# A change to a kernel

A Trainium2 kernel in raw Bass. Each change is traced through the code before it is run; then its result is given, and at the end why.

## The inputs

The reference program's inputs, by name, type and shape:

~~~text
L0_attn_x: float32 [4, 1024, 256]
L0_attn_W_theta: float32 [64, 256]
L0_attn_W_phi: float32 [64, 256]
L0_attn_W_g: float32 [256, 256]
L0_ffn_ln1_w: float32 [256]
L0_ffn_ln2_w: float32 [256]
L0_ffn_wqkv: float32 [384, 256]
L0_ffn_wo: float32 [256, 256]
L0_ffn_gate_w: float32 [8, 256]
L0_ffn_w13: float32 [8, 1024, 256]
L0_ffn_w2: float32 [8, 256, 512]
~~~

## The kernel

This version passes the check below. Parts that the changes do not touch are left out, as marked.

~~~python
# ... lines 1 to 3 stand in the diff
import concourse.bass as bass
from concourse import mybir
F32 = mybir.dt.float32
BF16 = mybir.dt.bfloat16
I32 = mybir.dt.int32
U32 = mybir.dt.uint32
ALU = mybir.AluOpType
ACT = mybir.ActivationFunctionType
AX = mybir.AxisListType
P = 128
NBATCH, SEQ, D = 4, 1024, 256
KD = D // P
TPB = SEQ // P
NTILE = NBATCH * TPB
LATENT = 64
NH, NKV, HD = 16, 4, 16
GRP = NH // NKV
QK = (NH + NKV) * HD
QKV = (NH + 2 * NKV) * HD
NE, TOPK, FFN = 8, 2, 512
KF = FFN // P
EPS = 1e-5
CH = 512
QR = SEQ // CH
# ... lines 28 to 30 left out
KPARTS = (3, 2, 1)
# ... lines 32 to 35 left out
NSTACK = 3
GROUPS = ((0,), (1,), (2,), (3,))
RW = D + 2
NOWHERE = 1 << 20
PAD_BLOCKS = 4
# ... lines 41 to 51 stand in the diff
NLEFT = max(LEFT) // P
assert all(n in (0, NLEFT * P) for n in LEFT)
MOST = 16
# ... lines 55 to 60 stand in the diff
        return [(jj, hh, 1, CH, (jj + 1) * P) for jj in range(TPR) for hh in range(GRP)]
    units = []
# ... lines 63 to 77 left out
HALF = TPB // 2
def gram_steps(b):
# ... lines 80 to 86 stand in the diff
    return [("scatter", gi, s, c) for s in range(TOPK) for c in range(len(GROUPS[gi]) * TPB)]
LATENCY, COLD, FIRST_ROWS = 0.05, 0.1, 4.0
DRAIN = {"PE": 0.15, "DVE": 0.08, "ACT": 0.11, "POOL": 0.04, "SP": 0.1}
# ... lines 90 to 105 left out
def work_of(step):
    stage, *at = step
    if stage == "gram":
        took = ("PE", 0.865 * TPB / gram_steps(at[0]))
# ... lines 110 to 118 left out
    if stage in ("score", "pv"):
        b, g, r, kt = at[:4]
        w = CH - max(kt * P - r * CH, 0)
        if stage == "score":
            n = heads_in(r, kt)[0]
            return ("PE", n * w / 2400 + 0.01), ("ACT", 0.06 + n * w / 1200)
# ... lines 125 to 133 stand in the diff
           "blockT", "up", "gatedT", "down")
WARM, WINDOW, WARM_TOOK, WARM_FROM = 0.8, 3.4, 0.22, 5.0
SPACING = 3.5
AHEAD = {"DVE": 1.7, "ACT": 1.9}
def plan():
    orders, steps, place = {e: [] for e in ENGINES}, [], {}
# ... lines 140 to 160 left out
        stage, b, i = step
        first = HALF // 2 if stage == "hT" else HALF
        return [(stage, b, i - 1)] if i == first else []
    def needs(step):
# ... lines 165 to 210 left out
        if stage in ("k_mm", "q1_mm", "q2_mm"):
# ... lines 212 to 281 left out
        if stage in ("rank", "wexp"):
# ... lines 283 to 307 left out
            return [scatter_steps(gi)[-1]] + [("blockT", b - NBLK), ("label", b - NBLK)] * (b >= NBLK)
# ... lines 309 to 312 left out
        if stage == "up":
            return [("blockT", b), ("fold", KD - 1, NE - 1), ("route", WORK[b][0], sum(route_steps(WORK[b][0])) - 1)] + gated_free(b) + (
                [("stage_even", b), ("stage_odd", b)] if b >= STAGED else [])
# ... lines 316 to 326 stand in the diff
        for i, step in enumerate(steps):
            yield first + (last - first) * i / max(len(steps) - 1, 1), step
    KTS = sum((r + 1) * TPR for r in range(QR))
    WHOLE = NKV * KTS
    def project(b):
        steps = [(0, ("load_x", b))]
        for half in range(2):
# ... lines 334 to 340 left out
        for half in range(2):
# ... lines 342 to 346 left out
    def close(b):
        steps = [("gate_h", b)] + [("xhat", b, j) for j in range(TPB)]
# ... lines 349 to 355 left out
    def sent(gi):
        steps = []
        for step in scatter_steps(gi):
# ... lines 359 to 373 left out
    def maxima():
        for n, (b, g) in enumerate(HEAD_GROUPS):
            steps = [s for r in range(QR) for s in [("max", b, g, r, u) for u in range(len(max_units(r)))] + [("maxT", b, g, r)]]
# ... lines 377 to 379 left out
    def stacks():
        for n, (b, g) in enumerate(HEAD_GROUPS):
            yield from spread_over((n - 1) * KTS - 6, (n - 1) * KTS, [("stack", b, g, c, qp) for c in range(QR) for qp in range(len(KPARTS))])
# ... lines 383 to 389 stand in the diff
    END = NBATCH * WHOLE
    streams = [(iter([(-1000.0, ("weights",))]), False), (iter([(-1000.0, ("pair",))]), False), (iter([(0.0, ("gate_wo",))]), False), (scores(), False), (((pv_at[s] + 1, s) for s in pvs), False), (masks(), False), (maxima(), False),
               (stacks(), False), (((pv_at["pv", *chunk_at(m), last_kt[m % QR]] + 2, ("pack", *chunk_at(m))) for m in range(NBATCH * NKV * QR)), False),
# ... lines 393 to 401 left out
    for stage in ("recip", "recip_store", "spread", "norm"):
        streams.append((iter([((b * KD + k + 1) * 2 * KTS + 3, (stage, b, k)) for b in range(NBATCH) for k in range(KD)]), False))
    for gi, g in enumerate(GROUPS):
        at = (g[-1] + 1) * WHOLE
# ... lines 406 to 415 left out
        at = (b + 1) * WHOLE
# ... lines 417 to 425 left out
        at = min(range(RING - n + 1), key=lambda i: max(empty[i:i + n]))
# ... lines 427 to 458 left out
        for engine in ENGINES:
# ... lines 460 to 499 left out
        for engine, pick in picks.items():
            if best is None or pick[1] < best[1][1]:
                best = engine, pick
        engine, (_, start, n, due, step, i) = best
# ... lines 504 to 537 left out
        if in_ring and engine in ("DVE", "ACT") and all(e not in ("DVE", "ACT") for e, _ in chain[i + 1:]):
# ... lines 539 to 545 left out
        self.engine, self.sem, self.passed = engine, sem, {}
    def wait_ge(self, name, n):
        if n > self.passed.get(name, 0):
            self.passed[name] = n
            self.engine.wait_ge(self.sem[name], n)
def slot(name, depth, m, parts=1):
    return f"{name}{m % depth}", 16 * parts * (m // depth + 1)
def mega_kernel(nc, x, wtheta, wphi, wgT, ln1, ln2, wqkvT, wo, woT, gateT, w13T, w2T,
                rope_q, rope_k, eye, tri, ids, out):
    with ExitStack() as ctx:
        orders, steps, place = plan()
        nth, last = {}, {}
        for step in steps:
            last[step[0]] = nth[step] = last.get(step[0], 0) + 1
        def sb(name, shape, dt=F32):
            return ctx.enter_context(nc.sbuf_tensor(name, shape, dt))[:]
        def carve(mem, sizes):
            at, views = 0, []
            for n in sizes:
                views.append(mem[:, at:at + n])
                at += n
            assert at <= mem.shape[1], (at, mem.shape)
            return views
        def grid(view, a):
            return view.rearrange("p (a b) -> p a b", a=a)
        w13_mem = sb("w13_mem", [P, KD * NE * 2 * FFN])
        w2_mem = sb("w2_mem", [P, NE * KF * D])
# ... lines 573 to 588 left out
        w13_s = w13_mem.rearrange("p (k n) -> p k n", k=KD)
        stack_n = (GRP + 1) * SEQ
        stack_mem = sb("stack_mem", [P, NSTACK * stack_n // 2])
        stack = [stack_mem.bitcast(BF16)[:, i * stack_n:(i + 1) * stack_n].rearrange("p (r h t) -> p r h t", r=QR, h=GRP + 1)
                 for i in range(NSTACK)]
        probs_mem = sb("probs_mem", [P, 2 * GRP * CH])
# ... lines 595 to 601 stand in the diff
        wo_s = sb("wo_s", [P, KD * (NE + D)]).rearrange("p (k n) -> p k n", k=KD)
        wo_in = attnT[:, 0, 0:KD * D].rearrange("p (k n) -> p k n", k=KD)
# ... lines 604 to 606 left out
        ident = sb("ident", [P, P])
# ... lines 608 to 610 left out
        before = sb("before", [P, P], BF16)
# ... lines 612 to 624 left out
        iota = sb("iota", [P, 32])
        iota128 = sb("iota128", [P, MOST + 1])
# ... lines 627 to 634 stand in the diff
        iota_left = sb("iota_left", [P, NLEFT])
        left_of = sb("left_of", [P, LAST * 3 * NE]).rearrange("p (g a e) -> p g a e", g=LAST, a=3)
        wt_f, wp_f = sets[1][0:LATENT, 0:D], sets[1][0:LATENT, D:2 * D]
        blocks = [sb(f"block{i}", [P, RW]) for i in range(NBLK)]
        blockT = [grid(sb(f"blockT{i}", [P, KD * P]), KD) for i in range(2)]
        gated = [sb(f"gated{i}", [P, FFN]) for i in range(2)]
        gatedT = [sb(f"gatedT{i}", [P, FFN]) for i in range(2)]
        def gated_of(w):
            return gated[w % 2] if w < STAGED else (gated + gatedT)[w % NGATED]
# ... lines 644 to 651 stand in the diff
        assert max(NB) * (NE - 1) <= 4 * n8
        routing = [carve(route_mem, route_sizes)] * len(GROUPS)
# ... lines 654 to 674 left out
        turn, free = {}, {}
        for step in steps:
# ... lines 677 to 686 left out
        rows = [nc.dram_tensor(f"routed{i}", [n * P + (LEFT + [0])[i + 1], RW], F32, kind="Internal").ap() for i, n in enumerate(NB)]
# ... lines 688 to 690 left out
        out_rows = out.rearrange("b n d -> (b n) d")
# ... lines 692 to 695 left out
        names = ["load_eye", "load_latent", "load_wg", "load_wqkv", "load_rope", "load_tri", "load_ids", "load_ln2", "load_wo", "load_gate",
                 "x_half0", "x_half1", "x1_store", "x1_load", "set", "ids", "carry_load", *[f"stack{i}_{c}" for i in range(NSTACK) for c in range(QR)],
                 "pair_mm", "xnT_mm", "gram_mm", "square_mm", "x1_mm", "hT_mm", "v_mm", "k_mm", "q1_mm", "q2_mm", "max_mm", "maxT_mm",
                 "score_mm", "pv_mm", "wo_mm", "gate_wo_mm", "rank_mm", "blockT_mm", "up_mm", "gatedT_mm", "down_mm",
                 "pair_out", "xnT_out", "gram_out", "square_out", "hT_out", "v_out", "split_hi", "split_mid", "exp", "pv_out", "gate_wo", "gate_h",
# ... lines 701 to 707 stand in the diff
        sem = {n: ctx.enter_context(nc.semaphore(n)) for n in names}
        def buffer_loaded(q, b, g, r):
            n = b * NKV + g
            for c in range(r + 1):
                q.wait_ge(f"stack{n % NSTACK}_{c}", 16 * 2 * len(KPARTS) * (n // NSTACK + 1))
# ... lines 713 to 729 left out
        def routed(gi, part):
            n = sum(sum(route_steps(i)) for i in range(gi))
            first, second, third = route_steps(gi)
# ... lines 733 to 735 left out
        def _(e):
            q = Queue(e, sem)
            def load_x(b):
                for i in range(2):
                    half = slice(i * TPB // 2, (i + 1) * TPB // 2)
# ... lines 741 to 768 left out
            for step in orders["SP"]:
# ... lines 770 to 811 left out
                elif stage == "pack":
                    b, g, r = at
                    m = chunk(b, g, r)
                    k, row = divmod(g * GRP * HD, P)
# ... lines 816 to 848 left out
                elif stage == "fill":
                    i, = at
                    m = nth[step] - 1
                    to = rows[LAST].rearrange("(n p) c -> p n c", p=P)[:, i * PAD_BLOCKS:min((i + 1) * PAD_BLOCKS, NB[LAST])]
# ... lines 853 to 865 left out
                elif stage == "w2":
# ... lines 867 to 869 left out
                    q.wait_ge(*slot("w2_load", 4, m - 4))
                    e.dma_start(w2_mem[:, ex * KF * D:(ex + 1) * KF * D].rearrange("p (k n) -> p k n", k=KF),
                                w2T[:, ex, :].rearrange("(k p) n -> p k n", p=P)).then_inc(sem[f"w2_load{m % 4}"], 16)
                elif stage == "fetch":
# ... lines 874 to 878 left out
                    if w >= NBLK:
# ... lines 880 to 886 stand in the diff
            q = Queue(e, sem)
            made = 0
            def setting():
                nonlocal made
                q.wait_ge("set", made)
                made += 1
            setting()
            e.memset(pad, 0.0).then_inc(sem["set"], 1)
            setting()
            e.memset(pad.bitcast(I32)[:, D:D + 1], NOWHERE).then_inc(sem["set"], 1)
            setting()
            e.memset(v1[:, :, :, :, HD:HD + 1], 1.0).then_inc(sem["set"], 1)
            for s in stack:
                setting()
                e.memset(s[STACK:STACK + NMAX, :, GRP, :], 1.0).then_inc(sem["set"], 1)
            setting()
            q.wait_ge("load_ids", 16)
            e.tensor_copy(hrow.bitcast(I32)[:, :, D], ids_s[:, 0:TPB]).then_inc(sem["set"], 1)
            setting()
            e.iota(iota, pattern=[[1, 32]], base=0, channel_multiplier=0, allow_small_or_imprecise_dtypes=True).then_inc(sem["set"], 1)
            setting()
            e.iota(iota128, pattern=[[P, MOST + 1]], base=0, channel_multiplier=0, allow_small_or_imprecise_dtypes=True).then_inc(sem["set"], 1)
            setting()
            e.memset(onesf, 1.0).then_inc(sem["set"], 1)
            setting()
# ... lines 912 to 917 stand in the diff
            e.memset(resets.rearrange("p (e t) -> p e t", e=NE)[:, :, 0:1], 0.0).then_inc(sem["set"], 1)
            for step in orders["POOL"]:
# ... lines 920 to 942 left out
                                    channel_multiplier=-1).then_inc(sem["mask"], 1)
# ... lines 944 to 951 left out
                    e.tensor_tensor(x1_late[:, j], x1_late[:, j], hrow[:, j, 0:D], ALU.add).then_inc(sem["base"], 1)
# ... lines 953 to 956 left out
                elif stage == "scatter":
# ... lines 958 to 971 left out
                    e.indirect_dma_start(rows[gi], bass.IndirectOffsetOnAxis(ap=places(gi)[0][s].bitcast(I32)[:, c:c + 1], axis=0),
                                         source, None).then_inc(sem[f"scatter{m % 6}"], 16)
# ... lines 974 to 992 stand in the diff
            for step in orders["ACT"]:
                stage, *at = step
                if stage == "pair":
                    q.wait_ge("pair_mm", 1)
                    e.activation(pairT, grid(turn[step][0], KD), ACT.Copy, scale=float(D) ** -0.5).then_inc(sem["pair_out"], 1)
# ... lines 998 to 1036 left out
                    e.activation(attnT.bitcast(BF16)[:, 0, j * D:(j + 1) * D], hrow[:, j, 0:D], ACT.Square, accum_out=sumsq[:, j:j + 1]).then_inc(sem["square_sum"], 1)
# ... lines 1038 to 1096 left out
                elif stage == "up" and at[1] == 0:
                    w, _ = at
                    q.wait_ge("up_mm", nth[step])
                    if w < STAGED:
                        q.wait_ge("gatedT_mm", w - 1)
                    elif w - NGATED >= STAGED:
                        q.wait_ge("down_mm", w - NGATED + 1)
                    else:
                        q.wait_ge("gatedT_mm" if w % NGATED < 2 else "down_mm", STAGED - (w % 2 == STAGED % 2))
# ... lines 1106 to 1124 stand in the diff
            made = {}
            def in_chain(name):
                q.wait_ge(name, made.get(name, 0))
                made[name] = made.get(name, 0) + 1
# ... lines 1129 to 1189 left out
            def route(gi):
                batches = GROUPS[gi]
                nt, nb = len(batches) * TPB, NB[gi]
                e1, e2, pos, tot, run_, wts, wk, small, jm, lpos, blk = routing[gi]
                lg = logits[:, gi % 2 * TPB:gi % 2 * TPB + nt]
                e1v, e2v, posv, totv, runv = (v.rearrange("p (e t) -> p t e", e=NE) for v in (e1, e2, pos, tot, run_))
# ... lines 1196 to 1202 left out
                def by_expert(v):
                    return v.unsqueeze(1).broadcast_to([P, nt, NE])
# ... lines 1205 to 1238 left out
                e.tensor_scalar(w2c, d, 1.0, 2.0, ALU.add, ALU.mult).then_inc(sem[n], 1)
# ... lines 1240 to 1245 left out
                yield
                q.wait_ge("rank_out", 2 * (gi + 1))
# ... lines 1248 to 1254 stand in the diff
                in_chain(n)
                e.tensor_tensor(run_, run_, tot, ALU.subtract).then_inc(sem[n], 1)
                yield
                in_chain(n)
                e.tensor_tensor(pos, pos, run_, ALU.add).then_inc(sem[n], 1)
                yield
                if gi:
                    old_first, old_end, old_n = (left_of[:, gi - 1, a] for a in range(3))
                    in_chain(n)
                    e.tensor_tensor(cnt, cnt, old_n, ALU.add).then_inc(sem[n], 1)
                    yield
# ... lines 1266 to 1276 stand in the diff
                yield
                in_chain(n)
                e.tensor_tensor_scan(endb, onesf[:, 0:NE], nblk, 0.0, ALU.mult, ALU.add).then_inc(sem[n], 1)
                yield
                in_chain(n)
                e.tensor_tensor(startb, endb, nblk, ALU.subtract).then_inc(sem[n], 1)
                yield
                if gi == LAST:
                    in_chain(n)
# ... lines 1286 to 1292 stand in the diff
                    in_chain(n)
                    e.tensor_scalar(taken, startb, -1.0, float(NB[gi]), ALU.mult, ALU.add).then_inc(sem[n], 1)
                    yield
                    in_chain(n)
                    e.scalar_tensor_tensor(taken, taken, 0.0, nblk, ALU.max, ALU.min).then_inc(sem[n], 1)
                    yield
                    in_chain(n)
                    e.tensor_scalar(taken, taken, float(P), None, ALU.mult).then_inc(sem[n], 1)
# ... lines 1301 to 1305 left out
                    e.tensor_tensor(number, cnt, taken, ALU.subtract).then_inc(sem[n], 1)
                    yield
                    in_chain(n)
                    e.tensor_tensor_scan(end, onesf[:, 0:NE], number, 0.0, ALU.mult, ALU.add).then_inc(sem[n], 1)
                    yield
                    in_chain(n)
                    e.tensor_tensor(first, end, number, ALU.subtract).then_inc(sem[n], 1)
                    yield
# ... lines 1314 to 1334 stand in the diff
                in_chain(n)
                e.tensor_tensor(e2, e2, pos, ALU.mult).then_inc(sem[n], 1)
                yield
                in_chain(n)
                e.tensor_reduce(q1, e1v, AX.X, ALU.add).then_inc(sem[n], 1)
                yield
                in_chain(n)
                e.tensor_reduce(q2, e2v, AX.X, ALU.add).then_inc(sem[n], 1)
# ... lines 1343 to 1349 left out
                if gi:
                    def of_left(v):
                        return v.unsqueeze(1).broadcast_to([P, NLEFT, NE])
                    m1, m2, m3 = (grid(v[:, 0:NLEFT * NE], NLEFT) for v in (e1, e2, tot))
                    rows_i = iota_left.unsqueeze(2).broadcast_to([P, NLEFT, NE])
# ... lines 1355 to 1358 left out
                    e.tensor_tensor(m2, rows_i, of_left(old_end), ALU.is_ge).then_inc(sem[n], 1)
                    yield
                    in_chain(n)
                    e.tensor_tensor(step_of, begin, old_first, ALU.subtract).then_inc(sem[n], 1)
                    yield
                    in_chain(n)
                    e.tensor_tensor(m1, m1, m2, ALU.subtract).then_inc(sem[n], 1)
                    yield
# ... lines 1367 to 1391 stand in the diff
                    yield
                    in_chain(n)
                    e.tensor_tensor(moved, moved, iota_left, ALU.add).then_inc(sem[n], 1)
                    yield
# ... lines 1396 to 1401 stand in the diff
                                ).then_inc(sem[n], 1)
                yield
                in_chain(n)
                e.tensor_reduce(acc, ended, AX.X, ALU.add).then_inc(sem[n], 1)
                yield
# ... lines 1407 to 1412 stand in the diff
                    chains[make, key] = make(*key)
                next(chains[make, key])
            for step in orders["DVE"]:
                stage, *at = step
                if stage == "prepare":
                    q.wait_ge("load_eye", 16)
                    e.tensor_copy(identb, ident).then_inc(sem["const"], 1)
# ... lines 1420 to 1444 left out
                elif stage == "x1":
                    b, i = at
                    to = x1[b % 2][:, 2 * i:2 * i + 2]
# ... lines 1448 to 1462 left out
                elif stage == "k_mm":
                    b, c = at
                    cols, n, bk = slice(c * CH, (c + 1) * CH), split_unit(b, c, 0), turn[step][0]
# ... lines 1466 to 1472 left out
                elif stage == "q2_mm":
                    b, c = at
                    cols, n = slice(c * CH, (c + 1) * CH), split_unit(b, c, 0)
                    first, second = turn["q1_mm", b, c][0], turn[step][0]
# ... lines 1477 to 1524 left out
                elif stage == "wo":
                    b, j = at
                    t = b * TPB + j
                    row = hgate[:, j, 0:NE + D]
# ... lines 1529 to 1552 left out
                elif stage == "rank":
                    gi, = at
                    bk, n8 = turn[step][0], len(GROUPS[gi]) * TPB * NE
# ... lines 1556 to 1570 left out
                    e.tensor_copy(blockT[w % 2], grid(turn[step][0][:, 0:KD * P], KD)).then_inc(sem["blockT_out"], 1)
                elif stage == "up":
                    w, half = at
                    if half == 0:
                        q.wait_ge("tanh", w + 1)
                        q.wait_ge("up_mm", nth[step])
                        e.scalar_tensor_tensor(gated_of(w), gated_of(w), 1.0, turn[step][0], ALU.add, ALU.mult).then_inc(sem["gated"], 1)
                    else:
                        q.wait_ge("up_mm", nth[step])
                        q.wait_ge("gated", 2 * w + 1)
                        e.tensor_tensor(gated_of(w), turn[step][0], gated_of(w), ALU.mult).then_inc(sem["gated"], 1)
# ... lines 1582 to 1588 stand in the diff
                    w, = at
                    gi, c = WORK[w]
# ... lines 1591 to 1600 stand in the diff
            offset = {}
            for step in orders["PE"]:
                stage, *at = step
                if step in turn:
                    bk, emptied_at = turn[step]
# ... lines 1606 to 1623 left out
                elif stage == "gram":
                    b, i = at
                    to = gram_parts(b)
# ... lines 1627 to 1630 left out
                elif stage == "square":
                    b, second = at
# ... lines 1633 to 1685 left out
                elif stage == "max":
# ... lines 1687 to 1693 left out
                    for c in range(nh):
# ... lines 1695 to 1697 left out
                        to = bk[:, CH:CH + w] if r else bk[:, c * pitch:c * pitch + w]
# ... lines 1699 to 1752 left out
                elif stage == "up":
                    w, half = at
                    gi, c = WORK[w]
                    q.wait_ge("blockT_out", w + 1)
# ... lines 1757 to 1788 stand in the diff
def rope_tables():
    inv_freq = (np.float32(1.0) / np.power(np.float32(THETA), np.arange(0, HD, 2, dtype=np.float32) / np.float32(HD))).astype(np.float32)
# ... lines 1791 to 1821 left out
~~~

## The check

Each version is built for the chip and then run in the instruction-level simulator with its race detector on. The run must end, and the outputs must be finite and agree with the reference within bounds. A version can fail by a data race, a semaphore race, a deadlock, NaN or inf, wrong values, a read of memory that it has not written, or a refusal by the build. The simulator fills memory that was never written with NaN and refuses most reads of bytes that still belong to an earlier tile. The race detector takes semaphore waits and drains, with what follows from them, as order. Queue order serves between TensorE's matmuls and transposes, except in the row-tile case below; on another engine it does not order a compute instruction's write after an earlier compute instruction's read, whatever the distance. It also counts as data races, when nothing orders them, two engines on one PSUM bank and 32-partition quadrant, reads included; two matmuls from different row tiles of one tiling mode into one bank and quadrant; and two Pool instructions in which different Q7 cores both read or both write the same 16 partitions, the cores being counted from each operand's start partition. A wait on an engine's compute instruction covers its earlier compute instructions. Most reads of SBUF or PSUM bytes last written under another tensor's name are refused, padding included.

## Change 1, to the kernel above

~~~diff
--- before.py
+++ after.py
@@ -1,3 +1,4 @@
+import itertools
 from collections import deque
 from contextlib import ExitStack
 import numpy as np
@@ -41,11 +42,12 @@
 NBLK, NYOUT, NLABEL = 4, 3, 8
 NSLOT, NGATED = 4, 4
 LAST = len(GROUPS) - 1
+HB = P // 2
 def split_rows():
     blocks, left = [], [0]
     for gi, g in enumerate(GROUPS):
         n = left[-1] + TOPK * len(g) * SEQ
-        blocks.append((n + NE * (P - 1)) // P if gi == LAST else -(-(n - NE * (P - 1)) // P))
+        blocks.append(-(-((n + NE * (HB - 1)) // HB) // 2) if gi == LAST else -(-(n - NE * (P - 1)) // P))
         left.append(n - blocks[-1] * P)
     return blocks, left[:-1]
 NB, LEFT = split_rows()
@@ -55,6 +57,10 @@
 assert all(LEFT[gi] + len(g) * SEQ <= MOST * P for gi, g in enumerate(GROUPS))
 WORK = [(gi, c) for gi in range(len(GROUPS)) for c in range(NB[gi])]
 STAGED = sum(NB[:2])
+HALVES = (LEFT[LAST] + TOPK * len(GROUPS[LAST]) * SEQ + NE * (HB - 1)) // HB
+SURE = -(-(LEFT[LAST] + TOPK * len(GROUPS[LAST]) * SEQ - NE * HB) // P)
+MIXED = len(WORK) - NB[LAST] + SURE
+NHALF = 2 * (NB[LAST] - SURE)
 HEAD_GROUPS = [(b, g) for b in range(NBATCH) for g in range(NKV)]
 def max_units(r):
     if r:
@@ -80,7 +86,7 @@
     return KD if b else TPB
 PROJECT_DUE = ((-900, -800), (-2, 24), (8, 36), (20, 48))
 def route_steps(gi):
-    return 14, 3 + 1 + 3 + 2 * (gi > 0) + 4 + (2 if gi == LAST else 13) + 6 + (0 if not gi else 8 if gi == LAST else 14), 3
+    return 14, 3 + 1 + 3 + 2 * (gi > 0) + 4 + (12 if gi == LAST else 13) + 6 + 14 * (gi > 0), 3 + 7 * (gi == LAST)
 def scatter_steps(gi):
     return new_rows(gi) + [("scatter", gi, TOPK, c) for c in range(NLEFT * (gi > 0))]
 def new_rows(gi):
@@ -125,9 +131,20 @@
         last = kt == KEYS[r][-1]
         return (("PE", 0.23 + w / 600), ("ACT", 0.49)) if last else (("PE", 0.23 + w / 600),)
     if stage == "up":
-        took = 1.72 if at[0] < STAGED else 1.82
+        took = 1.72 if at[0] < STAGED else 1.82 if at[0] < MIXED else 1.87
         return (("PE", took), ("DVE", 0.6)) if at[1] else (("PE", took), ("ACT", 0.49), ("DVE", 0.6))
+    if stage in ("stage_even", "stage_odd", "down") and at[0] >= MIXED:
+        return {"stage_even": (("ACT", 2.9),), "stage_odd": (("DVE", 2.05),), "down": (("PE", 1.85), ("DVE", 0.4), ("POOL", 3.6))}[stage]
     return WORK_OF[stage]
+def weights_at(w):
+    return (w - STAGED,) if w < MIXED else (MIXED - STAGED + 2 * (w - MIXED), MIXED - STAGED + 2 * (w - MIXED) + 1)
+def weights_before(w):
+    at = weights_at(w)[-1] - NSLOT
+    return [v for v in range(STAGED, w) if at in weights_at(v)]
+def adds(n):
+    return n + max(n - MIXED, 0) - (n == len(WORK) and HALVES % 2)
+def staged(w):
+    return w - STAGED + 1 if w < MIXED else MIXED - STAGED + 3 * (w - MIXED + 1)
 ENGINES = ("PE", "DVE", "ACT", "POOL", "SP")
 RING = 7
 IN_RING = ("pair", "xnT", "gram", "square", "x1", "hT", "v", "k_mm", "q1_mm", "q2_mm", "max", "maxT", "score", "wo", "gate_wo", "rank",
@@ -316,11 +333,11 @@
         if stage in ("stage_even", "stage_odd"):
             gi = WORK[b][0]
             return [("fold", KD - 1, NE - 1), ("route", gi, sum(route_steps(gi)) - 1)] + through(NBATCH - 1, NKV - 1) + [pvs[-1]] + (
-                [("up", b - NSLOT, 1)] if b - NSLOT >= STAGED else [])
+                [("up", w, 1) for w in weights_before(b)]) + ([("w2", NE - 1)] + [("down", b - 2)] * (b - 2 >= MIXED) if b >= MIXED else [])
         if stage == "gatedT":
             return [("up", b, 1)] + [("down", b - 2)] * (b > 1)
         if stage == "down":
-            return [("gatedT", b) if b < STAGED else ("up", b, 1), ("label", b), ("w2", NE - 1)] + [("base_store", GROUPS[WORK[b][0]][-1], TPB - 1)]
+            return [("gatedT", b) if b < STAGED or b >= MIXED else ("up", b, 1), ("label", b), ("w2", NE - 1)] + [("base_store", GROUPS[WORK[b][0]][-1], TPB - 1)]
         return []
     FILLS = [("fill", i) for i in range(-(-NB[LAST] // PAD_BLOCKS))]
     def spread_over(first, last, steps):
@@ -383,7 +400,7 @@
     def experts():
         n, steps = len(WORK), [("blockT", 0)]
         for w in range(n + 1):
-            steps += [("up", w, 0)] * (w < n) + [("gatedT", w - 1)] * (0 < w <= STAGED) + [("blockT", w + 1)] * (w + 1 < n)
+            steps += [("up", w, 0)] * (w < n) + [("gatedT", w - 1)] * (0 < w <= STAGED or w > MIXED) + [("blockT", w + 1)] * (w + 1 < n)
             steps += [("up", w, 1)] * (w < n) + [("down", w - 1)] * (w > 0)
         return [(LATER + i, s) for i, s in enumerate(steps)]
     LATER = 1e5
@@ -595,7 +612,8 @@
         probs = [p.rearrange("p (h q) -> p h q", h=GRP) for p in (probs_mem[:, 0:GRP * CH], probs_mem[:, GRP * CH:])]
         hgate = sb("hrow", [P, TPB * (NE + RW)]).rearrange("p (t c) -> p t c", t=TPB)
         hrow = hgate[:, :, NE:]
-        attnT = sb("attnT", [P, KD * SEQ]).rearrange("p (k t) -> p k t", k=KD)
+        attnT_mem = sb("attnT", [P, KD * SEQ])
+        attnT = attnT_mem.rearrange("p (k t) -> p k t", k=KD)
         heads_out = [sb("heads_out0", [P, CH]), sb("heads_out1", [P, CH])]
         recip_rows = sb("recip_rows", [P, SEQ])
         sums = sb("sums", [P, 2 * GRP * SEQ // P])
@@ -627,8 +645,9 @@
         onesf = sb("onesf", [P, NE])
         falling = sb("falling", [P, NE])
         resets = sb("resets", [P, NE * TPB])
-        bexp_mem = sb("bexp", [1, sum(NB)], I32)
-        bexp = [bexp_mem[:, sum(NB[:i]):sum(NB[:i + 1])] for i in range(len(GROUPS))]
+        bexp_mem = sb("bexp", [1, MIXED + NHALF], I32)
+        bexp = [bexp_mem[:, sum(NB[:i]):min(sum(NB[:i + 1]), MIXED)] for i in range(len(GROUPS))]
+        bexp_half = bexp_mem[:, MIXED:]
         tri_in = recip_rows[:, 0:2 * P]
         left_rows = sb("left_rows", [P, NLEFT * RW]).rearrange("p (t c) -> p t c", t=NLEFT)
         pad = left_rows[:, 0]
@@ -644,8 +663,12 @@
         youts = [sb(f"yout{i}", [P, D]) for i in range(NYOUT)]
         slots = [grid(m[:, i * KD * 2 * FFN:(i + 1) * KD * 2 * FFN], KD) for m in (probs_mem, stack_mem) for i in range(2)]
         assert len(slots) == NSLOT
+        behind = carve(stack_mem[:, 2 * KD * 2 * FFN:], [KF * D] * 3)
+        *mixedT, heads_left = carve(attnT_mem, [FFN, FFN, KF * D])
+        w2_slots = behind + [heads_left]
         labels = sb("labels", [P, NLABEL * 2])
         labels = [labels[:, 2 * i:2 * i + 2] for i in range(NLABEL)]
+        second_rows = sb("second_rows", [P, NHALF // 2], I32)
         n8 = TPB * NE
         route_sizes = [n8, n8, n8, n8, n8, 4 * TPB, 2 * TPB, 11 * NE, MOST * NE, NLEFT + 1, max(NB) + 1]
         route_mem = sb("route_mem", [P, sum(route_sizes)])
@@ -701,7 +724,7 @@
                  "weight_exp", "tanh", "gatedT_out", "stage_even", "stage_odd", "xhat", "w13", "gate_w", "square_sum",
                  "const", "wqkv", "stats", "aggr", "norm1", "xn", "x1", "stats2", "aggr2", "norm2", "h", "rope", "split_sum", "split_res", "split_lo",
                  "max", "neg", "recip", "norm", "x2", "norm3", "h2", "logits", "route", "rank_out", "weight",
-                 "blockT_out", "gated", "y", "label", "mask", "base", "add_out"]
+                 "blockT_out", "gated", "y", "label", "second", "mask", "base", "add_out"]
         for name, depth in (("split_store", 4), ("max_load", 2), ("recips_store", 2), ("spread", 2), ("pack", 2),
                             ("base_store", 4), ("w13_load", 4), ("w2_load", 4), ("block_load", 6), ("pad_store", 2), ("scatter", 6)):
             names += [f"{name}{i}" for i in range(depth)]
@@ -880,7 +903,7 @@
                         q.wait_ge("blockT_mm", w - NBLK + 1)
                         q.wait_ge("label", w - NBLK + 1)
                     e.dma_start(blocks[w % NBLK], rows[gi][c * P:(c + 1) * P, :]).then_inc(sem[f"block_load{w % 6}"], 16)
-            q.wait_ge("add_out", 16 * len(WORK))
+            q.wait_ge("add_out", 16 * adds(len(WORK)))
             landed(q, "base_store", 4, NTILE)
         @block.gpsimd
         def _(e):
@@ -912,6 +935,8 @@
             e.iota(iota_left, pattern=[[P, NLEFT]], base=0, channel_multiplier=1, allow_small_or_imprecise_dtypes=True).then_inc(sem["set"], 1)
             setting()
             e.iota(falling, pattern=[[-1, NE]], base=NE, channel_multiplier=0, allow_small_or_imprecise_dtypes=True).then_inc(sem["set"], 1)
+            setting()
+            e.memset(second_rows, NOWHERE).then_inc(sem["set"], 1)
             setting()
             e.memset(resets, 1.0).then_inc(sem["set"], 1)
             setting()
@@ -974,19 +999,28 @@
                 elif stage == "label":
                     w, = at
                     q.wait_ge(*slot("block_load", 6, w))
-                    q.wait_ge("add_out", 16 * (w - NLABEL + 1))
+                    q.wait_ge("add_out", 16 * adds(w - NLABEL + 1))
                     q.wait_ge("y", w - NLABEL + 1)
-                    e.tensor_copy(labels[w % NLABEL].bitcast(I32), blocks[w % NBLK].bitcast(I32)[:, D:D + 2]).then_inc(sem["label"], 1)
+                    if w >= MIXED and adds(w + 1) - adds(w) > 1:
+                        q.wait_ge("set", 15)
+                        e.tensor_copy(second_rows[HB:P, w - MIXED:w - MIXED + 1], blocks[w % NBLK].bitcast(I32)[HB:P, D:D + 1]).then_inc(sem["second"], 1)
+                        e.tensor_copy(labels[w % NLABEL].bitcast(I32)[0:HB], blocks[w % NBLK].bitcast(I32)[0:HB, D:D + 2]).then_inc(sem["second"], 1)
+                        e.tensor_copy(labels[w % NLABEL][HB:P, 1:2], blocks[w % NBLK][HB:P, D + 1:D + 2]).then_inc(sem["second"], 1)
+                        e.memset(labels[w % NLABEL].bitcast(I32)[HB:P, 0:1], NOWHERE).then_inc(sem["label"], 1)
+                    else:
+                        e.tensor_copy(labels[w % NLABEL].bitcast(I32), blocks[w % NBLK].bitcast(I32)[:, D:D + 2]).then_inc(sem["label"], 1)
                 elif stage == "down":
                     w, = at
                     gi, _ = WORK[w]
                     q.wait_ge("label", w + 1)
-                    q.wait_ge("add_out", 16 * w)
                     q.wait_ge("y", w + 1)
                     landed(q, "base_store", 4, (GROUPS[gi][-1] + 1) * TPB)
-                    e.indirect_dma_start(out_rows, bass.IndirectOffsetOnAxis(ap=labels[w % NLABEL].bitcast(I32)[:, 0:1], axis=0), youts[w % NYOUT], None,
-                                         bounds_check=NBATCH * SEQ - 1, oob_is_err=False, compute_op=ALU.add).then_inc(sem["add_out"], 16)
-            q.wait_ge("add_out", 16 * len(WORK))
+                    for i in range(adds(w + 1) - adds(w)):
+                        to = second_rows[:, w - MIXED:w - MIXED + 1] if i else labels[w % NLABEL].bitcast(I32)[:, 0:1]
+                        q.wait_ge("add_out", 16 * (adds(w) + i))
+                        e.indirect_dma_start(out_rows, bass.IndirectOffsetOnAxis(ap=to, axis=0), youts[w % NYOUT], None,
+                                             bounds_check=NBATCH * SEQ - 1, oob_is_err=False, compute_op=ALU.add).then_inc(sem["add_out"], 16)
+            q.wait_ge("add_out", 16 * adds(len(WORK)))
         @block.scalar
         def _(e):
             q = Queue(e, sem)
@@ -1106,19 +1140,31 @@
                     e.activation(gated_of(w), turn[step][0], ACT.Tanh, scale=0.5).then_inc(sem["tanh"], 1)
                 elif stage == "gatedT":
                     w, = at
-                    q.wait_ge("gatedT_mm", w + 1)
+                    q.wait_ge("gatedT_mm", nth[step])
                     q.wait_ge("down_mm", w - 1)
-                    e.activation(gatedT[w % 2], turn[step][0], ACT.Copy).then_inc(sem["gatedT_out"], 1)
+                    if w >= MIXED:
+                        q.wait_ge("square_sum", NTILE)
+                    e.activation(gatedT[w % 2] if w < STAGED else mixedT[w % 2], turn[step][0], ACT.Copy).then_inc(sem["gatedT_out"], 1)
                 elif stage == "stage_even":
                     w, = at
                     gi, c = WORK[w]
                     q.wait_ge("w13", KD * NE)
                     q.wait_ge("route", routed(gi, "all"))
                     attention_done(q)
-                    if w - NSLOT >= STAGED:
-                        q.wait_ge("up_mm", 2 * (w - NSLOT + 1))
-                    at_w = e.value_load(bexp[gi][0:1, c:c + 1], min_val=0, max_val=(NE - 1) * 2 * FFN)
-                    e.activation(slots[w % NSLOT][:, 0], w13_s[:, 0, bass.ds(at_w, 2 * FFN)], ACT.Copy).then_inc(sem["stage_even"], 1)
+                    for v in weights_before(w):
+                        q.wait_ge("up_mm", 2 * (v + 1))
+                    if w >= MIXED:
+                        for i in range(4):
+                            q.wait_ge(f"w2_load{i}", 16 * (NE // 4))
+                        q.wait_ge("square_sum", NTILE)
+                        if w - 2 >= MIXED:
+                            q.wait_ge("down_mm", w - 1)
+                    for i, n in enumerate(weights_at(w)):
+                        of = bexp[gi][0:1, c:c + 1] if w < MIXED else bexp_half[0:1, 2 * (w - MIXED) + i:2 * (w - MIXED) + i + 1]
+                        at_w = e.value_load(of, min_val=0, max_val=(NE - 1) * 2 * FFN)
+                        e.activation(slots[n % NSLOT][:, 0], w13_s[:, 0, bass.ds(at_w, 2 * FFN)], ACT.Copy).then_inc(sem["stage_even"], 1)
+                        if w >= MIXED and i == 0:
+                            e.activation(w2_slots[2 * (w % 2) + i], w2_mem[:, bass.ds(at_w, KF * D)], ACT.Copy).then_inc(sem["stage_even"], 1)
         @block.vector
         def _(e):
             q = Queue(e, sem)
@@ -1248,7 +1294,7 @@
                 in_chain(n)
                 e.tensor_tensor_scan(run_, resets, tot, 0.0, ALU.mult, ALU.add).then_inc(sem[n], 1)
                 yield
-                cnt, nblk, endb, startb, taken, begin, more, step_of, m3_from, _, _ = (small[:, a * NE:(a + 1) * NE] for a in range(11))
+                cnt, nblk, endb, startb, taken, begin, more, step_of, m3_from, half, halves = (small[:, a * NE:(a + 1) * NE] for a in range(11))
                 in_chain(n)
                 e.tensor_copy(cnt, runv[:, nt - 1]).then_inc(sem[n], 1)
                 yield
@@ -1266,11 +1312,13 @@
                     in_chain(n)
                     e.tensor_tensor(posv, posv, by_expert(old_n), ALU.add).then_inc(sem[n], 1)
                     yield
-                bounds, beyond = (iota128[:, 0:MOST], ALU.is_gt) if gi == LAST else (iota128[:, 1:MOST + 1], ALU.is_ge)
-                jmv = jm.rearrange("p (e j) -> p e j", e=NE)
-                in_chain(n)
-                e.tensor_tensor(jmv, cnt.unsqueeze(2).broadcast_to([P, NE, MOST]), bounds.unsqueeze(1).broadcast_to([P, NE, MOST]), beyond
-                                ).then_inc(sem[n], 1)
+                jmv, counts = jm.rearrange("p (e j) -> p e j", e=NE), cnt.unsqueeze(2).broadcast_to([P, NE, MOST])
+                in_chain(n)
+                if gi == LAST:
+                    e.scalar_tensor_tensor(jmv, counts, -float(HB), iota128[:, 0:MOST].unsqueeze(1).broadcast_to([P, NE, MOST]), ALU.add, ALU.is_gt
+                                           ).then_inc(sem[n], 1)
+                else:
+                    e.tensor_tensor(jmv, counts, iota128[:, 1:MOST + 1].unsqueeze(1).broadcast_to([P, NE, MOST]), ALU.is_ge).then_inc(sem[n], 1)
                 yield
                 in_chain(n)
                 e.tensor_reduce(nblk, jmv, AX.X, ALU.add).then_inc(sem[n], 1)
@@ -1286,7 +1334,22 @@
                     e.tensor_scalar(begin, startb, float(P), None, ALU.mult).then_inc(sem[n], 1)
                     yield
                     in_chain(n)
-                    e.tensor_tensor(posv, posv, by_expert(begin), ALU.add).then_inc(sem[n], 1)
+                    e.tensor_scalar(taken, nblk, float(P), None, ALU.mult).then_inc(sem[n], 1)
+                    yield
+                    in_chain(n)
+                    e.tensor_tensor(half, cnt, taken, ALU.is_gt).then_inc(sem[n], 1)
+                    yield
+                    in_chain(n)
+                    e.tensor_tensor_scan(halves, onesf[:, 0:NE], half, 0.0, ALU.mult, ALU.add).then_inc(sem[n], 1)
+                    yield
+                    in_chain(n)
+                    e.tensor_tensor(half, halves, half, ALU.subtract).then_inc(sem[n], 1)
+                    yield
+                    in_chain(n)
+                    e.scalar_tensor_tensor(more, half, float(HB), taken, ALU.mult, ALU.subtract).then_inc(sem[n], 1)
+                    yield
+                    in_chain(n)
+                    e.scalar_tensor_tensor(more, endb[:, NE - 1:NE].broadcast_to([P, NE]), float(P), more, ALU.mult, ALU.add).then_inc(sem[n], 1)
                     yield
                 else:
                     first, end, number = (left_of[:, gi, a] for a in range(3))
@@ -1314,21 +1377,21 @@
                     in_chain(n)
                     e.scalar_tensor_tensor(more, first, float(NB[gi] * P), taken, ALU.add, ALU.subtract).then_inc(sem[n], 1)
                     yield
-                    in_chain(n)
-                    e.tensor_tensor(totv, posv, by_expert(taken), ALU.is_ge).then_inc(sem[n], 1)
-                    yield
-                    in_chain(n)
-                    e.tensor_tensor(more, more, begin, ALU.subtract).then_inc(sem[n], 1)
-                    yield
-                    in_chain(n)
-                    e.tensor_tensor(totv, totv, by_expert(more), ALU.mult).then_inc(sem[n], 1)
-                    yield
-                    in_chain(n)
-                    e.tensor_tensor(posv, posv, by_expert(begin), ALU.add).then_inc(sem[n], 1)
-                    yield
-                    in_chain(n)
-                    e.tensor_tensor(pos, pos, tot, ALU.add).then_inc(sem[n], 1)
-                    yield
+                in_chain(n)
+                e.tensor_tensor(totv, posv, by_expert(taken), ALU.is_ge).then_inc(sem[n], 1)
+                yield
+                in_chain(n)
+                e.tensor_tensor(more, more, begin, ALU.subtract).then_inc(sem[n], 1)
+                yield
+                in_chain(n)
+                e.tensor_tensor(totv, totv, by_expert(more), ALU.mult).then_inc(sem[n], 1)
+                yield
+                in_chain(n)
+                e.tensor_tensor(posv, posv, by_expert(begin), ALU.add).then_inc(sem[n], 1)
+                yield
+                in_chain(n)
+                e.tensor_tensor(pos, pos, tot, ALU.add).then_inc(sem[n], 1)
+                yield
                 in_chain(n)
                 e.tensor_tensor(e1, e1, pos, ALU.mult).then_inc(sem[n], 1)
                 yield
@@ -1367,25 +1430,24 @@
                     in_chain(n)
                     e.tensor_tensor(m1, m1, of_left(step_of), ALU.mult).then_inc(sem[n], 1)
                     yield
-                    if gi != LAST:
-                        in_chain(n)
-                        e.tensor_tensor(m3_from, taken, old_n, ALU.min).then_inc(sem[n], 1)
-                        yield
-                        in_chain(n)
-                        e.tensor_tensor(m3_from, m3_from, old_first, ALU.add).then_inc(sem[n], 1)
-                        yield
-                        in_chain(n)
-                        e.tensor_tensor(m3, rows_i, of_left(m3_from), ALU.is_ge).then_inc(sem[n], 1)
-                        yield
-                        in_chain(n)
-                        e.tensor_tensor(m3, m3, m2, ALU.subtract).then_inc(sem[n], 1)
-                        yield
-                        in_chain(n)
-                        e.tensor_tensor(m3, m3, of_left(more), ALU.mult).then_inc(sem[n], 1)
-                        yield
-                        in_chain(n)
-                        e.tensor_tensor(m1, m1, m3, ALU.add).then_inc(sem[n], 1)
-                        yield
+                    in_chain(n)
+                    e.tensor_tensor(m3_from, taken, old_n, ALU.min).then_inc(sem[n], 1)
+                    yield
+                    in_chain(n)
+                    e.tensor_tensor(m3_from, m3_from, old_first, ALU.add).then_inc(sem[n], 1)
+                    yield
+                    in_chain(n)
+                    e.tensor_tensor(m3, rows_i, of_left(m3_from), ALU.is_ge).then_inc(sem[n], 1)
+                    yield
+                    in_chain(n)
+                    e.tensor_tensor(m3, m3, m2, ALU.subtract).then_inc(sem[n], 1)
+                    yield
+                    in_chain(n)
+                    e.tensor_tensor(m3, m3, of_left(more), ALU.mult).then_inc(sem[n], 1)
+                    yield
+                    in_chain(n)
+                    e.tensor_tensor(m1, m1, m3, ALU.add).then_inc(sem[n], 1)
+                    yield
                     moved = jm[:, 0:NLEFT]
                     in_chain(n)
                     e.tensor_reduce(moved, m1, AX.X, ALU.add).then_inc(sem[n], 1)
@@ -1396,6 +1458,7 @@
                     in_chain(n)
                     e.tensor_copy(lpos[:, 0:NLEFT].bitcast(I32), moved).then_inc(sem[n], 1)
                     yield
+                nb = SURE if gi == LAST else nb
                 acc, ended = blk[0:1, 0:nb], grid(route_mem[0:1, 0:nb * (NE - 1)], nb)
                 in_chain(n)
                 e.tensor_tensor(ended, iota[0:1, 0:nb].unsqueeze(2).broadcast_to([1, nb, NE - 1]), endb[0:1, 0:NE - 1].unsqueeze(1).broadcast_to([1, nb, NE - 1]), ALU.is_ge
@@ -1407,6 +1470,31 @@
                 in_chain(n)
                 e.tensor_scalar(bexp[gi], acc, float(2 * FFN), None, ALU.mult).then_inc(sem[n], 1)
                 yield
+                if gi == LAST:
+                    ends, past = jm[0:1, 0:2 * NE - 1], jm[0:1, 2 * NE:2 * NE + NHALF]
+                    acc, ended = blk[0:1, 0:NHALF], grid(route_mem[0:1, 0:NHALF * (2 * NE - 1)], NHALF)
+                    in_chain(n)
+                    e.tensor_scalar(ends[:, 0:NE], endb[0:1], 2.0, -2.0 * SURE, ALU.mult, ALU.add).then_inc(sem[n], 1)
+                    yield
+                    in_chain(n)
+                    e.tensor_scalar(past, iota[0:1, 0:NHALF], ends[:, NE - 1:NE], -float(NE), ALU.is_ge, ALU.mult).then_inc(sem[n], 1)
+                    yield
+                    in_chain(n)
+                    e.tensor_scalar(ends[:, NE:], halves[0:1, 0:NE - 1], ends[:, NE - 1:NE], None, ALU.add).then_inc(sem[n], 1)
+                    yield
+                    in_chain(n)
+                    e.tensor_tensor(ended, iota[0:1, 0:NHALF].unsqueeze(2).broadcast_to([1, NHALF, 2 * NE - 1]), ends.unsqueeze(1).broadcast_to([1, NHALF, 2 * NE - 1]),
+                                    ALU.is_ge).then_inc(sem[n], 1)
+                    yield
+                    in_chain(n)
+                    e.tensor_reduce(acc, ended, AX.X, ALU.add).then_inc(sem[n], 1)
+                    yield
+                    in_chain(n)
+                    e.tensor_tensor(acc, acc, past, ALU.add).then_inc(sem[n], 1)
+                    yield
+                    in_chain(n)
+                    e.tensor_scalar(bexp_half, acc, float(2 * FFN), None, ALU.mult).then_inc(sem[n], 1)
+                    yield
             chains = {}
             def go_on(make, *key):
                 if (make, key) not in chains:
@@ -1582,7 +1670,7 @@
                 elif stage == "down":
                     w, = at
                     q.wait_ge("down_mm", w + 1)
-                    q.wait_ge("add_out", 16 * (w - NYOUT + 1))
+                    q.wait_ge("add_out", 16 * adds(w - NYOUT + 1))
                     q.wait_ge("label", w + 1)
                     e.tensor_scalar(youts[w % NYOUT], turn[step][0][:, 0:D], labels[w % NLABEL][:, 1:2], None, ALU.mult).then_inc(sem["y"], 1)
                 elif stage == "stage_odd":
@@ -1591,10 +1679,20 @@
                     q.wait_ge("w13", KD * NE)
                     q.wait_ge("route", routed(gi, "all"))
                     attention_done(q)
-                    if w - NSLOT >= STAGED:
-                        q.wait_ge("up_mm", 2 * (w - NSLOT + 1))
-                    at_w = e.value_load(bexp[gi][0:1, c:c + 1], min_val=0, max_val=(NE - 1) * 2 * FFN)
-                    e.tensor_copy(slots[w % NSLOT][:, 1], w13_s[:, 1, bass.ds(at_w, 2 * FFN)]).then_inc(sem["stage_odd"], 1)
+                    for v in weights_before(w):
+                        q.wait_ge("up_mm", 2 * (v + 1))
+                    if w >= MIXED:
+                        for i in range(4):
+                            q.wait_ge(f"w2_load{i}", 16 * (NE // 4))
+                        q.wait_ge("square_sum", NTILE)
+                        if w - 2 >= MIXED:
+                            q.wait_ge("down_mm", w - 1)
+                    for i, n in enumerate(weights_at(w)):
+                        of = bexp[gi][0:1, c:c + 1] if w < MIXED else bexp_half[0:1, 2 * (w - MIXED) + i:2 * (w - MIXED) + i + 1]
+                        at_w = e.value_load(of, min_val=0, max_val=(NE - 1) * 2 * FFN)
+                        e.tensor_copy(slots[n % NSLOT][:, 1], w13_s[:, 1, bass.ds(at_w, 2 * FFN)]).then_inc(sem["stage_odd"], 1)
+                        if w >= MIXED and i == 1:
+                            e.tensor_copy(w2_slots[2 * (w % 2) + i], w2_mem[:, bass.ds(at_w, KF * D)]).then_inc(sem["stage_odd"], 1)
         @block.tensor
         def _(e):
             q = Queue(e, sem)
@@ -1757,32 +1855,42 @@
                     if half == 0:
                         q.wait_ge("route", routed(gi, "all"))
                         q.wait_ge("w13", KD * NE)
+                    if half == 0 and w < MIXED:
                         offset[w] = e.value_load(bexp[gi][0:1, c:c + 1], min_val=0, max_val=(NE - 1) * 2 * FFN)
                     if w < STAGED:
                         for k in range(KD):
                             m = e.matmul(bk, blockT[w % 2][:, k], w13_s[:, k, bass.ds(offset[w] + half * FFN, FFN)],
                                          start=(k == 0), stop=(k == KD - 1))
                     else:
-                        q.wait_ge("stage_even", w - STAGED + 1)
-                        q.wait_ge("stage_odd", w - STAGED + 1)
+                        q.wait_ge("stage_even", staged(w))
+                        q.wait_ge("stage_odd", staged(w))
+                    if w >= MIXED:
+                        for k in range(KD):
+                            for i, n in enumerate(weights_at(w)):
+                                m = e.matmul(bk[i * HB:(i + 1) * HB], blockT[w % 2][:, k, i * HB:(i + 1) * HB], slots[n % NSLOT][:, k, half * FFN:(half + 1) * FFN],
+                                             start=(k == 0), stop=(k == KD - 1))
+                    elif w >= STAGED:
                         for c in range(KF):
                             for k in range(KD):
-                                m = e.matmul(bk[:, c * P:(c + 1) * P], slots[w % NSLOT][:, k, half * FFN + c * P:half * FFN + (c + 1) * P], blockT[w % 2][:, k],
+                                m = e.matmul(bk[:, c * P:(c + 1) * P], slots[weights_at(w)[0] % NSLOT][:, k, half * FFN + c * P:half * FFN + (c + 1) * P], blockT[w % 2][:, k],
                                              start=(k == 0), stop=(k == KD - 1))
                     m.then_inc(sem["up_mm"], 1)
                 elif stage == "gatedT":
                     w, = at
                     q.wait_ge("gated", 2 * (w + 1))
                     for k in range(KF):
-                        m = e.transpose(bk[:, k * P:(k + 1) * P], gated[w % 2][:, k * P:(k + 1) * P], ident)
+                        m = e.transpose(bk[:, k * P:(k + 1) * P], gated_of(w)[:, k * P:(k + 1) * P], ident)
                     m.then_inc(sem["gatedT_mm"], 1)
                 elif stage == "down":
                     w, = at
-                    q.wait_ge(*(("gatedT_out", w + 1) if w < STAGED else ("gated", 2 * (w + 1))))
-                    rowsT = gatedT[w % 2] if w < STAGED else gated_of(w)
+                    q.wait_ge(*(("gated", 2 * (w + 1)) if STAGED <= w < MIXED else ("gatedT_out", nth["gatedT", w])))
+                    rowsT = gatedT[w % 2] if w < STAGED else gated_of(w) if w < MIXED else mixedT[w % 2]
                     for i in range(4):
                         q.wait_ge(f"w2_load{i}", 16 * (NE // 4))
-                    for k in range(KF):
+                    for k, i in itertools.product(range(KF), range(2)) if w >= MIXED else ():
+                        m = e.matmul(bk[i * HB:(i + 1) * HB, 0:D], rowsT[:, k * P + i * HB:k * P + (i + 1) * HB], w2_slots[2 * (w % 2) + i][:, k * D:(k + 1) * D],
+                                     start=(k == 0), stop=(k == KF - 1))
+                    for k in range(KF) if w < MIXED else ():
                         m = e.matmul(bk[:, 0:D], rowsT[:, k * P:(k + 1) * P], w2_mem[:, bass.ds(offset[w] + k * D, D)],
                                      start=(k == 0), stop=(k == KF - 1))
                     m.then_inc(sem["down_mm"], 1)
~~~

### Trace

1. Inventory, in diff order.
- itertools is imported.
- HB=64; NB, HALVES, SURE, MIXED and NHALF change.
- route_steps, work_of, weights_at, weights_before, adds and staged set counts and costs.
- Planner needs for stage_even, stage_odd and down change, and experts() gains late gatedT steps.
- attnT_mem, mixedT, w2_slots, second_rows and bexp_half are new views or tensors.
- Semaphore "second" is new, and "set" gains one increment.
- Pool label and down, ACT gatedT and stage_even, the DVE route chain, DVE down and stage_odd, and PE up, gatedT and down change.

2. Sizes. Group 0: n=2048, blocks=ceil(1032/128)=9, left 896. Groups 1 and 2: n=2944, 16 blocks, left 896. Last: (2944+504)//64=53, so NB=27. Thus LEFT=[0,896,896,896], NLEFT=7, len(WORK)=68, STAGED=25, HALVES=53, SURE=ceil(2432/128)=19, MIXED=60, NHALF=16. The LEFT assertion holds.

3. Do 27 blocks suffice? jmv counts j with cnt-64 > 128j. cnt=64 gives no full block and one half; cnt=65 gives one full block; cnt=129 gives one full plus one half. Each expert therefore uses ceil(cnt/64) halves, at most 53 in total, so F+ceil(H/2) is at most 27. F is at least 19, which makes the SURE blocks always full.

4. Positions. `taken`=128*nblk. `half` becomes the exclusive prefix, and `more`=64*half-taken+128F. After `more - begin` and the masked add, a row at or past taken lands at pos-taken+128F+64*half. Leftover rows use m3_from=min(taken, old_n) with the same `more`, so they follow the same formula. The top row is 53*64=3392, inside 3456. `small` has 11*NE columns, so indices 9 and 10 for half and halves fit.

5. Does route_steps match the yields? LAST middle: begin, taken, half, halves, half, more, more are 7, and the five dedented ones make 12. The leftover part is now 14 for every gi>0. The tail is 3 plus ends, past, ends, ended, reduce, add, bexp_half, which is 7. All agree, so routed(3,"all") covers bexp_half.

6. Expert lookup. `bexp[3]` is bexp_mem[:,41:60], 19 wide, equal to nb=SURE. For half slot i: if i<ends[7], the count over ends[0:8] gives the expert. Otherwise 8 plus the halves count minus 8 gives it, at most 7. The value_load maximum 7168 holds. `ended` is 16*15=240 columns of route_mem, inside the first 256 (e1, e2, pos, tot). jm use ends at column 32 of 128. Each op waits through in_chain.

7. Weight slots. w=60 takes n=35,36 (slots 3,0); weights_before gives at=32, v=57, and slot 3's earlier user, n=31, is v=56, covered by the same up_mm count. w=61 takes 37,38 and waits on v=59. w=62 takes 39,40 and waits on v=60. w=67 takes 49,50, at=46, which is v=65. w=29 waits on v=25 as formerly. No slot is overwritten early.

8. Stage counts. Before w=60 each staging semaphore stands at 35. stage_even adds slot, w2, slot =3; stage_odd adds slot, slot, w2 =3. staged(60)=38 and staged(67)=59, matching. PE down follows up on the same queue, so w2_slots are ready.

9. New memory views. stack_mem has 7680 columns; behind starts at 4096 and takes 3072, ending at 7168. attnT_mem: 512+512+1024=2048 exactly. All names are the original tensors. The ACT Square scratch in attnT and the wo reads must be finished: `q.wait_ge("square_sum", NTILE)` stands in both staging branches and in gatedT. Tile 31's square follows its wo result. Stack 2 reads rest on attention_done, whose body is left out. The w2_slots reuse waits `down_mm >= w-1`, covering w-2. KF*D=1024=2*FFN, so at_w indexes w2_mem correctly.

10. PE up, w=60: output bk[0:64] and bk[64:128], K=128, M=64, N=512 fp32, one bank. Do the two start flags clear each other? A first matmul clears only the bank times the quadrants written, by the Trainium skill's PSUM page; 0-63 and 64-127 are different quadrants. All matmuls use full rows, so no two row tiles share the bank. The output has tokens on partitions, which the added gatedT transposes before down.

11. gatedT and down. nth["gatedT",60]=26 after 25 early ones; gatedT_mm and gatedT_out both reach 26. mixedT[w%2] waits for down(w-2). gated_of(60)=gated[0]; its next writer, up(64), waits down_mm>=61, after the transpose. Down reads rowsT columns k*128+i*64 with w2_slots[2*(w%2)+i]. `offset[w]` is not touched for w>=60.

12. adds(60)=60, adds(61)=62, adds(67)=74, adds(68)=75. Block 67 can hold only the first half, since 3392=26*128+64, so one add suffices. The labels slot waits adds(w-7), the yout slot adds(w-2), and both add DMAs of a mixed block are serialised by `16 * (adds(w) + i)`. A token in both halves of a block is thus never doubled in one DMA.

13. "set": pad 1-2, v1 3, stacks 4-6, hrow 7, iota 8, iota128 9, onesf 10, iota_left 11, falling 12, second_rows 13, resets 14-15. The wait for 15 closes second_rows. Could a left-out wait for 14 now miss the last resets memset? Route reads resets after batch 0's attention. Pool's later mask instructions cover its earlier ones for anything that follows them, though those waits are left out.

14. Q7 cores in label(60). Three instructions start at partition 64, so cores 0-3 serve 64-127, where full copies use cores 4-7. On the same bytes: labels[4] was last written whole by label(52), ordered through add_out. second_rows is ordered by set. blocks[0] was read whole by label(56), ordered through block_load, which SP issues after label>=57. The copies to labels[0:64] and [64:128] never overlap. One question stays: label(59), a full copy of other tensors, has no printed wait before label(60). If the detector counts partitions regardless of bytes, that pair is a race, and so is 66 against 67. The Trainium skill's hazard concerns data that another core wrote, and no such bytes are shared here.

15. Operands. scalar_tensor_tensor takes an immediate and two SBUF inputs; `past` mixes a pointer and an immediate; the second_rows memset is I32. Growth is tens of bytes.

16. Weighing. Arithmetic, counts and reuse close. The riskiest new access is the Pool write and read at partitions 64-127, closed bytewise by `q.wait_ge("set", 15)` and the add_out and block_load waits. The leading failure would be a core-level race between label(59) and label(60). A pass is forecast with moderate confidence.

Verdict before the run: it passes the check (chance of passing: 64 in 100).

### Result

The version failed with a data race.

~~~text
RaceCondition: Serialization hazard (Pool instruction with Q7 core 4 reading SBUF partitions 64-79 then Pool instruction with Q7 core 0 reading SBUF partitions 64-79): the earlier instruction completes at semaphore $198 >= 880 and engine Pool has only waited for $198 >= 864 when the current instruction issues; two Q7 cores both reading, or both writing, the same 16 SBUF partitions at the same time can corrupt data and hang the Pool engine (seen on trn2 hardware). Make the Pool engine wait for the earlier instruction's completion before it issues the current one.
Earlier instruction:
I-2666 :  PL DMACopy out=[dt.float32@out_0_set:[[256, 4096], [1, 256]]] in=[dt.float32@yout0_set:[[256, 128], [1, 256]], dt.int32@labels_set+12:[[16, 128], [1, 1]], R[Pool_val_4095_2664]] queue=qPoolDynamic mode=Copy oob_is_err=False cce_op=AluOpType.add single_packet=False ant_dge_precooked=False  update:S[add_out]+=16
Current instruction:
I-2669 :  PL TensorCopy wait:S[set]>=15 out=[dt.int32@second_rows_set+512:[[8, 64], [1, 1]]] in=[dt.int32@block0_set+16768:[[258, 64], [1, 1]]]  update:S[second]++1
~~~

## Trying a fix

Step 14 raised core numbering but paired label(60) with label(59); the message names an add DMA. yout0, labels offset 12 (slot 6) and completion 880 = 16*55 give w=54. Its `down` waited for 16*adds(54)=864. It reads all partitions, so core 4 reads 64-79. label(60) follows before any wait for 880; its new `second_rows[HB:P, ...]` copy starts at partition 64, so core 0 reads 64-79. The `set` wait orders neither. The other instructions at `HB:P` slip alike, also against full copies and later adds. A repair has to keep every Pool operand starting at partition 0. Masking all 128 rows with a per-partition bound removes the mismatch itself.

~~~diff
--- before.py
+++ after.py
@@ -670,4 +670,5 @@
         labels = [labels[:, 2 * i:2 * i + 2] for i in range(NLABEL)]
         second_rows = sb("second_rows", [P, NHALF // 2], I32)
+        sides = sb("sides", [P, 2], I32)
         n8 = TPB * NE
         route_sizes = [n8, n8, n8, n8, n8, 4 * TPB, 2 * TPB, 11 * NE, MOST * NE, NLEFT + 1, max(NB) + 1]
@@ -937,9 +938,11 @@
             e.iota(falling, pattern=[[-1, NE]], base=NE, channel_multiplier=0, allow_small_or_imprecise_dtypes=True).then_inc(sem["set"], 1)
             setting()
-            e.memset(second_rows, NOWHERE).then_inc(sem["set"], 1)
-            setting()
             e.memset(resets, 1.0).then_inc(sem["set"], 1)
             setting()
             e.memset(resets.rearrange("p (e t) -> p e t", e=NE)[:, :, 0:1], 0.0).then_inc(sem["set"], 1)
+            setting()
+            e.iota(sides[:, 0:1], pattern=[[1, 1]], base=-(HB - 1) * NBATCH * SEQ, channel_multiplier=NBATCH * SEQ).then_inc(sem["set"], 1)
+            setting()
+            e.iota(sides[:, 1:2], pattern=[[1, 1]], base=HB * NBATCH * SEQ, channel_multiplier=-NBATCH * SEQ).then_inc(sem["set"], 1)
             for step in orders["POOL"]:
                 stage, *at = step
@@ -1003,9 +1006,9 @@
                     q.wait_ge("y", w - NLABEL + 1)
                     if w >= MIXED and adds(w + 1) - adds(w) > 1:
-                        q.wait_ge("set", 15)
-                        e.tensor_copy(second_rows[HB:P, w - MIXED:w - MIXED + 1], blocks[w % NBLK].bitcast(I32)[HB:P, D:D + 1]).then_inc(sem["second"], 1)
-                        e.tensor_copy(labels[w % NLABEL].bitcast(I32)[0:HB], blocks[w % NBLK].bitcast(I32)[0:HB, D:D + 2]).then_inc(sem["second"], 1)
-                        e.tensor_copy(labels[w % NLABEL][HB:P, 1:2], blocks[w % NBLK][HB:P, D + 1:D + 2]).then_inc(sem["second"], 1)
-                        e.memset(labels[w % NLABEL].bitcast(I32)[HB:P, 0:1], NOWHERE).then_inc(sem["label"], 1)
+                        q.wait_ge("set", made)
+                        ids_of = blocks[w % NBLK].bitcast(I32)[:, D:D + 1]
+                        e.tensor_tensor(second_rows[:, w - MIXED:w - MIXED + 1], ids_of, sides[:, 1:2], ALU.max).then_inc(sem["second"], 1)
+                        e.tensor_copy(labels[w % NLABEL][:, 1:2], blocks[w % NBLK][:, D + 1:D + 2]).then_inc(sem["second"], 1)
+                        e.tensor_tensor(labels[w % NLABEL].bitcast(I32)[:, 0:1], ids_of, sides[:, 0:1], ALU.max).then_inc(sem["label"], 1)
                     else:
                         e.tensor_copy(labels[w % NLABEL].bitcast(I32), blocks[w % NBLK].bitcast(I32)[:, D:D + 2]).then_inc(sem["label"], 1)
~~~

Every printed label operand now starts at partition 0, so cores match the add DMAs and full copies. `sides` is at most 0 on the kept half and at least 4096 on the other, so `bounds_check` drops exactly that half; all values stay below 2^24. `resets` returns to set counts 13 and 14, with the iotas at 15 and 16. Risks are integer max or the iota base being refused, eight bytes per partition, and a fault hidden in the mixed blocks. Chance of passing: 72 in 100.

The patched version was refused by the build.

~~~text
AssertionError: tensor_tensor on nc.gpsimd: max on dt.int32 tiles is rejected by neuron-cc (NCC_EBIR039 "Integer operation max with dtype int32 not supported on Pool engine"): the neuron-cc build used here keeps 32-bit integer compares, max and min on the Vector engine by policy (the compiler back end's canOpExecuteOnPool), not for want of a Pool datapath; use nc.vector.tensor_tensor, and revisit this check if neuron-cc changes that policy
  line 1930, in kernel: mega_kernel(nc, *args, out)
  line 909, in mega_kernel: @block.gpsimd
  line 1010, in _: e.tensor_tensor(second_rows[:, w - MIXED:w - MIXED + 1], ids_of, sides[:, 1:2], ALU.max).then_inc(sem["second"], 1)
~~~

### A second try, on top of the first

The first try's cause is not refuted: the build refused its patch before any simulation, so the cure for the cores is untested. The fault is in the patch: `label` issued `e.tensor_tensor(second_rows[...], ids_of, sides[:, 1:2], ALU.max)` on `nc.gpsimd` with all three operands I32, and the compiler keeps 32-bit integer max on the Vector engine. The following `labels` max would be refused too. The Trainium skill's GPSIMD page allows an all-int32 `tensor_tensor` add there and calls it exact. A repair can therefore supply bounds that can be added: zero on the kept half, NBATCH*SEQ on the other. The comparison belongs on DVE, in the last route chain before its positions exist, so no scatter, fetch or label of those blocks precedes it.

~~~diff
--- before.py
+++ after.py
@@ -671,4 +671,5 @@
         second_rows = sb("second_rows", [P, NHALF // 2], I32)
         sides = sb("sides", [P, 2], I32)
+        side_of = sb("side_of", [P, 2])
         n8 = TPB * NE
         route_sizes = [n8, n8, n8, n8, n8, 4 * TPB, 2 * TPB, 11 * NE, MOST * NE, NLEFT + 1, max(NB) + 1]
@@ -942,7 +943,7 @@
             e.memset(resets.rearrange("p (e t) -> p e t", e=NE)[:, :, 0:1], 0.0).then_inc(sem["set"], 1)
             setting()
-            e.iota(sides[:, 0:1], pattern=[[1, 1]], base=-(HB - 1) * NBATCH * SEQ, channel_multiplier=NBATCH * SEQ).then_inc(sem["set"], 1)
+            e.iota(side_of[:, 0:1], pattern=[[1, 1]], base=-HB, channel_multiplier=1, allow_small_or_imprecise_dtypes=True).then_inc(sem["set"], 1)
             setting()
-            e.iota(sides[:, 1:2], pattern=[[1, 1]], base=HB * NBATCH * SEQ, channel_multiplier=-NBATCH * SEQ).then_inc(sem["set"], 1)
+            e.iota(side_of[:, 1:2], pattern=[[1, 1]], base=HB - 1, channel_multiplier=-1, allow_small_or_imprecise_dtypes=True).then_inc(sem["set"], 1)
             for step in orders["POOL"]:
                 stage, *at = step
@@ -1006,9 +1007,9 @@
                     q.wait_ge("y", w - NLABEL + 1)
                     if w >= MIXED and adds(w + 1) - adds(w) > 1:
-                        q.wait_ge("set", made)
+                        q.wait_ge("second", 1)
                         ids_of = blocks[w % NBLK].bitcast(I32)[:, D:D + 1]
-                        e.tensor_tensor(second_rows[:, w - MIXED:w - MIXED + 1], ids_of, sides[:, 1:2], ALU.max).then_inc(sem["second"], 1)
+                        e.tensor_tensor(second_rows[:, w - MIXED:w - MIXED + 1], ids_of, sides[:, 1:2], ALU.add).then_inc(sem["second"], 1)
                         e.tensor_copy(labels[w % NLABEL][:, 1:2], blocks[w % NBLK][:, D + 1:D + 2]).then_inc(sem["second"], 1)
-                        e.tensor_tensor(labels[w % NLABEL].bitcast(I32)[:, 0:1], ids_of, sides[:, 0:1], ALU.max).then_inc(sem["label"], 1)
+                        e.tensor_tensor(labels[w % NLABEL].bitcast(I32)[:, 0:1], ids_of, sides[:, 0:1], ALU.add).then_inc(sem["label"], 1)
                     else:
                         e.tensor_copy(labels[w % NLABEL].bitcast(I32), blocks[w % NBLK].bitcast(I32)[:, D:D + 2]).then_inc(sem["label"], 1)
@@ -1342,4 +1343,6 @@
                     in_chain(n)
                     e.tensor_tensor(half, cnt, taken, ALU.is_gt).then_inc(sem[n], 1)
+                    q.wait_ge("set", 16)
+                    e.tensor_scalar(sides, side_of, 0.0, float(NBATCH * SEQ), ALU.is_ge, ALU.mult).then_inc(sem["second"], 1)
                     yield
                     in_chain(n)
~~~

Only integer adds remain on Pool, all operands at partition 0. `side_of` holds p-64 and 63-p, so DVE's `sides` is 0 or 4096 and an unwanted index exceeds 4095; padding stays out of range. Pool increments `second` only after waiting for DVE's one, so that semaphore stays ordered. No route step count changes. The `set` total recounts to 16; a count too high would deadlock. A mixed-block fault may still be hidden, as that part has not run to its end. Chance of passing: 76 in 100.

The patched version passed the check.

The run confirms that the patch cures the fault in the simulator (not run on a chip); no hunk was tested alone. A mixed label now also waits for DVE's `sides`. That no scatter precedes this rests on left-out waits, but `q.wait_ge("second", 1)` orders the read regardless. "has to keep every Pool operand" overstates: "Make the Pool engine wait" would also do. The literal 16 must follow `made`. "The other instructions at `HB:P` slip alike" is too wide: the `memset` there reads nothing, so by the check's rule it can collide with a full copy's write but not with an add's read. "Only integer adds remain on Pool" holds only for the `tensor_tensor` instructions of a mixed label; a `tensor_copy` stays beside them.

## Why change 1 failed

The rule comes from the check: two Pool instructions that nothing orders collide when different cores both read, or both write, the same 16 partitions, even without a shared byte. Before the change, `label` made one full copy from partition 0, so its cores agreed with those of the adds.

On a chip the message reports corruption or a hang for such pairs (not run here). For DMAs the DMA page gives descriptor writing to two cores, whereas the message assigns a core a read; the compute pair named in step 14 does not depend on that.

The trace in hindsight. Step 14 went wrong. It counted correctly that "cores 0-3 serve 64-127, where full copies use cores 4-7", then closed with "no such bytes are shared here". The check names two Pool instructions in which different cores both read the same 16 partitions, whatever the bytes. So its "If the detector counts partitions regardless of bytes" was already answered, and the stale-data hazard it cited is another rule.

It also compared only label steps and left out Pool's indirect adds. Setting `16 * adds(w - NLABEL + 1)` = 848 at label 60 beside block 54's completion at 880 shows that this add may still be open. Step 16 repeated the error by calling the access "closed bytewise".

The pair of labels 59 and 60 that step 14 named has no printed wait that orders it and is likely a second instance, as is 66 against 67 (neither was reported by a run). The patched version has neither, since its label operands start at partition 0. The sizes, positions, slot reuse and stage counts of steps 2 to 12 stand on recount.

To carry over. When a change makes a Pool instruction start at a partition other than 0, map each operand's cores from its start and compare them with every Pool instruction before or after it, indirect DMAs included, that no wait or explicit drain orders against it: different cores must not both read, or both write, the same 16 partitions, even if no byte is shared.
